# A change to a kernel

A Trainium2 kernel in raw Bass. Each change is traced through the code before it is run; then its result is given, and at the end why.

## The inputs

From the reference program:

~~~python
kernel_name = 'mk_lm_tower_d1_tok_ids1024_r4_69df43'
~~~

The reference program's inputs, by name, type and shape:

~~~text
x: int32 [32, 512]
L0_tok_W: float32 [256, 50257]
L0_attn_Win_f: float32 [1024, 256]
L0_attn_convw_f: float32 [512, 4]
L0_attn_convb_f: float32 [512]
L0_attn_Wx_f: float32 [80, 512]
L0_attn_Wdt_f: float32 [512, 16]
L0_attn_bdt_f: float32 [512]
L0_attn_Alog_f: float32 [512, 32]
L0_attn_Dp_f: float32 [512]
L0_attn_Wout_f: float32 [256, 512]
L0_attn_ln_g_f: float32 [256]
L0_attn_ln_b_f: float32 [256]
L0_attn_Win_b: float32 [1024, 256]
L0_attn_convw_b: float32 [512, 4]
L0_attn_convb_b: float32 [512]
L0_attn_Wx_b: float32 [80, 512]
L0_attn_Wdt_b: float32 [512, 16]
L0_attn_bdt_b: float32 [512]
L0_attn_Alog_b: float32 [512, 32]
L0_attn_Dp_b: float32 [512]
L0_attn_Wout_b: float32 [256, 512]
L0_attn_ln_g_b: float32 [256]
L0_attn_ln_b_b: float32 [256]
L0_attn_Wfuse: float32 [256, 512]
L0_attn_bfuse: float32 [256]
L0_ffn_ln1_weight: float32 [256]
L0_ffn_ln1_bias: float32 [256]
L0_ffn_ln2_weight: float32 [256]
L0_ffn_ln2_bias: float32 [256]
L0_ffn_qkv_weight: float32 [384, 256]
L0_ffn_proj_weight: float32 [256, 256]
L0_ffn_router_weight: float32 [256, 8]
L0_ffn_moe_w1: float32 [8, 256, 512]
L0_ffn_moe_w2: float32 [8, 512, 256]
~~~

## The kernel

This version passes the check below. Parts that the changes do not touch are left out, as marked.

~~~python
import numpy as np
from contextlib import ExitStack
import concourse.bass as bass
from concourse import mybir
F32 = mybir.dt.float32
F32R = mybir.dt.float32r
BF16 = mybir.dt.bfloat16
I32 = mybir.dt.int32
U32 = mybir.dt.uint32
ALU = mybir.AluOpType
ACT = mybir.ActivationFunctionType
AX_X = mybir.AxisListType.X
P = 128
DM = 256
# ... lines 15 to 24 left out
SEQ = 512
NSEQ = 32
TT = SEQ // P
# ... lines 28 to 34 left out
def mamba_stage(nc, tok_ids, table, w, h1_dram):
    ctx = ExitStack()
    with ctx:
        def sb(name, shape, dt=F32):
            return ctx.enter_context(nc.sbuf_tensor(name, shape, dt))
# ... lines 40 to 68 left out
        stats = sb("stats", [P, TT, 6])
        mv = sb("mv", [P, TT, 2])
# ... lines 71 to 107 left out
        S = {n: sem("m_" + n) for n in names}
# ... lines 109 to 118 left out
        def _(sp):
            for d in range(DIRS):
# ... lines 121 to 126 left out
                sp.dma_start(wout[d][:], k["Wout"].rearrange("(m p) e -> p m e", p=P)).then_inc(S["ld_w"], 16)
                sp.dma_start(wfus[d][:], k["Wfuse"].rearrange("(k p) e -> p k e", p=P)).then_inc(S["ld_w"], 16)
                sp.dma_start(convw[d][:], k["convw"].rearrange("(m p) e -> p m e", p=P)).then_inc(S["ld_w"], 16)
                sp.dma_start(amat[d][:], k["Alog"].rearrange("(m p) e -> p m e", p=P)).then_inc(S["ld_w"], 16)
                for dst, name in ((convb, "convb"), (bdt, "bdt"), (dp, "Dp"), (lng, "ln_g"), (lnb, "ln_b")):
                    sp.dma_start(dst[d][:], k[name]).then_inc(S["ld_w"], 16)
                if d == 0:
                    sp.dma_start(bfus[:], k["bfuse"]).then_inc(S["ld_w"], 16)
# ... lines 135 to 142 left out
            def store(s):
                sp.wait_ge(S["fin_ok"], TT * (2 * s + 2))
                dst = h1_dram[bass.ds(s * SEQ, SEQ), :].rearrange("(j p) c -> p j c", p=P)
                sp.dma_start(dst, h1o[:]).then_inc(S["h1_st"], 16)
# ... lines 147 to 179 left out
        def _(pool):
# ... lines 181 to 195 left out
            def gather(s):
# ... lines 197 to 200 left out
                pool.tensor_copy(idc[:], ids[:, bass.ds(s * TT, TT)]).then_inc(S["idc_ok"], 1)
# ... lines 202 to 206 left out
            def ln_scale(s):
                wait_apart(pool, S["st_ok"], s + 1)
                pool.tensor_scalar(r4[:], mv[:, :, 1], 1.0, EPS, ALU.mult, ALU.add).then_inc(S["lnv_ok"], 1)
# ... lines 210 to 216 left out
            def keep_residual(s):
# ... lines 218 to 221 left out
                pool.tensor_tensor(h0c[:, bass.ds(s % 2, 1)].squeeze(1), g[:],
                                   cvec[:].unsqueeze(1).to_broadcast([P, TT, DM]), ALU.add).then_inc(S["h0_ok"], 1)
            def scan_inputs(t, d):
                pool.wait_ge(S["bcast"], 16 * (t + 1))
                for m in range(MD):
                    pool.wait_ge(S["dt_ok"], t + 1)
                    pool.tensor_tensor(wk[:, m, :], v[:, m, :], uc[d][:, m, :], ALU.mult).then_inc(S["dtu_ok"], 1)
# ... lines 229 to 231 left out
                    pool.tensor_tensor(tp[:, m, :], wk[:, m, :], bb[d][:, 0, :], ALU.mult).then_inc(S["tp_ok"], 1)
# ... lines 233 to 255 left out
        def _(act):
            act.wait_ge(S["ld_w"], 16 * (13 * DIRS + 1))
# ... lines 258 to 299 left out
            def v_copy(t, d, tiles):
                for m in tiles:
# ... lines 302 to 306 left out
                    act.activation(v[:, m, :], pj[m][:], ACT.Identity, bias=bdt[d][:, m:m + 1]
                                   ).then_inc(S["v_ok"], 1)
# ... lines 309 to 403 left out
        def _(pe):
            mm = nc.tensor.matmul
            pe.wait_ge(S["c_tab"], 5)
            pe.wait_ge(S["ld_w"], 16 * (13 * DIRS + 1))
# ... lines 408 to 459 left out
            def state_sum(t):
# ... lines 461 to 465 left out
                mm(pss[:], smask0[:], bcp[:], start=True, stop=True).then_inc(S["s_ps"], 1)
# ... lines 467 to 525 left out
        def _(dve):
            tt, ts, stt = nc.vector.tensor_tensor, nc.vector.tensor_scalar, nc.vector.scalar_tensor_tensor
            dve.wait_ge(S["ld_w"], 16 * (13 * DIRS + 1))
# ... lines 529 to 534 left out
            for d in range(DIRS):
                nc.vector.tensor_reduce(almin[d][:], amat[d][:, :, 1:NS], AX_X, ALU.min).then_inc(S["prep_v"], 1)
                dve.wait_ge(S["prep_v"], 2 * d + 1)
                ts(amat[d][:], amat[d][:], ALOG_TOP, None, ALU.min).then_inc(S["prep_v"], 1)
            for d in range(DIRS):
                nc.vector.tensor_reduce(wmean[:, d, :], wout[d][:], AX_X, ALU.add).then_inc(S["prep_v"], 1)
            dve.wait_ge(S["prep_v"], 3 * DIRS)
            ts(wmean[:], wmean[:], 1.0 / DM, None, ALU.mult).then_inc(S["prep_v"], 1)
# ... lines 543 to 575 left out
            def xt_low(s):
                for k in range(KD):
                    dve.wait_ge(S["xt_ok"], KD * s + k + 1)
                    tt(xt[1][:, k, :], pj[k][:], xt[0][:, k, :].bitcast(F32), ALU.subtract).then_inc(S["xl_ok"], 1)
            def conv(t, d):
                for pair, n in ((0, 0), (0, 1), (0, 2), (1, 0), (1, 1), (1, 2)):
# ... lines 582 to 584 left out
                    for m in (2 * pair, 2 * pair + 1):
# ... lines 586 to 589 left out
                        stt(uc[d][:, m, to], pj[m][:, of], convw[d][:, m, tap:tap + 1], uc[d][:, m, to],
                            ALU.mult, ALU.add).then_inc(S["cv"], 1)
            def bc_product(t, d):
                dve.wait_ge(S["xd_ok"], t + 1)
                if not (isinstance(t, int) and t == 0):
                    dve.wait_ge(S["s_ps"], t)
                    dve.wait_ge(S["qd_ps"], t)
                tt(bcp[:], px[NS:2 * NS, :], xd[d][0:NS, :], ALU.mult).then_inc(S["bc_ok"], 1)
                nc.vector.tensor_reduce(xmax[2 * NS:NX, :], xd_rows(d), AX_X, ALU.max,
                                        apply_absolute_value=True).then_inc(S["xm_ok"], 1)
            def dead_test(t, d):
# ... lines 601 to 603 left out
                tt(dgt[:], alb[d][:], px[:, 0:MD], ALU.subtract).then_inc(S["gt_ok"], 1)
                dve.wait_ge(S["gt_ok"], 2 * t + 1)
                stt(dgt[:], dgt[:], DEAD_LOG, alok[d][:], ALU.is_gt, ALU.mult).then_inc(S["gt_ok"], 1)
            def dead_mask(t, d):
                dve.wait_ge(S["cnt_ps"], t + 1)
                nc.vector.tensor_reduce(dct[:], px[:, 8:8 + MD], AX_X, ALU.add).then_inc(S["fl_ok"], 1)
                dve.wait_ge(S["fl_ok"], 3 * t + 1)
                ts(dall[:], dct[:], DI - 0.5, None, ALU.is_gt).then_inc(S["fl_ok"], 1)
                ts(live[0:1, d:d + 1], dct[0:1, :], DI - 0.5, None, ALU.is_le).then_inc(S["fl_ok"], 1)
# ... lines 613 to 616 left out
            def softplus(t):
# ... lines 618 to 622 left out
                for h, mm in pairs():
                    dve.wait_ge(S["g_ok"], NP * t + h + 1)
                    tt(wk[:, mm, :], y[:, mm, :], wk[:, mm, :], ALU.subtract).then_inc(S["d0_ok"], 1)
            def softplus_end(t):
                dve.wait_ge(S["d0_ok"], NP * (t + 1))
                stt(v[:], v[:], 0.0, wk[:], ALU.max, ALU.add).then_inc(S["dt_ok"], 1)
# ... lines 629 to 635 left out
            def dead_part(t, d):
                dve.wait_ge(S["s_ps"], t + 1)
# ... lines 638 to 649 left out
            def more_states(t, d):
# ... lines 651 to 653 left out
                with dve.If(go > 0):
                    with dve.Fori(1, NS) as n:
# ... lines 656 to 659 left out
                        for m in range(MD):
                            at = MD * c + m + 1
                            dve.wait_ge(S["e_y"], at)
                            tt(eh, wk[:, m, :], bb[1 - d][:, 0, :], ALU.mult).then_inc(S["e_tp"], 1)
                            dve.wait_ge(S["e_tp"], at)
                            dve.wait_ge(S["e_da"], at)
                            nc.vector.tensor_tensor_scan(sq[:, 0, step], y[:, m, step], sq[:, 0, step], 0.0, ALU.mult, ALU.add
                                                         ).then_inc(S["e_h"], 1)
                            dve.wait_ge(S["e_h"], at + 1)
                            tt(eh, eh, bb[1 - d][:, 1, :], ALU.mult).then_inc(S["e_hc"], 1)
                            dve.wait_ge(S["e_hc"], at)
                            dve.wait_ge(S["q2_ok"], MD * (t + 1))
                            tt(qq[:, m, :], qq[:, m, :], eh, ALU.add).then_inc(S["e_y"], 1)
# ... lines 673 to 676 left out
            def sums(t):
                for h, mm in pairs():
                    dve.wait_ge(S["hc_ok"], t + 1)
                    dve.wait_ge(S["q2_ok"], MD * t + 2 * h + 2)
                    tt(tp[:, mm, :], tp[:, mm, :], qq[:, mm, :], ALU.add).then_inc(S["yv_ok"], 1)
            def gate(t, d):
# ... lines 683 to 685 left out
                for h, mm in pairs():
                    dve.wait_ge(S["yv_ok"], NP * t + h + 1)
                    tt(yz[:, mm, :], tp[:, mm, :], zs[d][:, mm, :], ALU.mult).then_inc(S["yz_ok"], 1)
            def finish(t, d, s_of):
# ... lines 690 to 692 left out
                elif not (isinstance(s_of, int) and s_of == 0):
# ... lines 694 to 696 left out
                for j in range(TT):
                    dve.wait_ge(S["f_ps"], 2 * t + j // 2 + 1)
                    src = h0c[:, bass.ds(s_of % 2, 1), j, :].squeeze(1)
                    dst = src if d == 0 else h1o[:, j, :]
                    stt(dst, po[j // 2][:, (j % 2) * DM:(j % 2 + 1) * DM], r3[:, j:j + 1], src,
                        ALU.mult, ALU.add).then_inc(S["fin_ok"], 1)
# ... lines 703 to 742 left out
NCH = 32
BB = 16
NG = 4
NQ = 4
HD = 16
S_A = 32
NE = 8
QK = NQ + NG + 1
QT = 3
BANKS = (2, 3, 0, 1)
AV_BANK = (0, 1, 3, 2)
V_BANK = (2, 3)
# ... lines 755 to 760 stand in the diff
PICKS = 14
ROUTES = 27
TABLES = 11 + NQ + 2 + 2 * NE + NQ
NT = NSEQ * SEQ // P
MASKED = -2.0 ** 127
def attention_stage(nc, w, h1_dram, out, xd_dram, both_all):
    ctx = ExitStack()
    with ctx:
        def sb(name, shape, dt=F32):
            return ctx.enter_context(nc.sbuf_tensor(name, shape, dt))
        wq = sb("a_wq", [P, KD, QT, P])
        wp = sb("a_wp", [P, 2, DM])
        wr = sb("a_wr", [P, KD, NE])
        lnw = sb("a_lnw", [P, 2, KD])
        lnb = sb("a_lnb", [P, 2, KD])
        ident = sb("a_ident", [P, P])
        cmask = sb("a_cmask", [P, S_A])
# ... lines 778 to 790 stand in the diff
        kb = sb("a_kb", [GD + S_A, BB, NG, S_A])
        vs = sb("a_vs", [P, BB, NG, S_A])
        vb = sb("a_vb", [P, BB, NG * HD])
        ss = sb("a_ss", [P, BB, NG, S_A])
        mx = sb("a_mx", [P, BB, NG])
        sm = sb("a_sm", [P, BB, NG])
# ... lines 797 to 803 stand in the diff
        st2 = sb("a_st2", [P, TT, 6])
        mv2 = sb("a_mv2", [P, TT, 2])
        ve2 = sb("a_ve2", [P, TT])
        rr2 = sb("a_rr2", [P, TT])
        x2t = sb("a_x2t", [P, KD, SEQ])
        lgc = sb("a_lgc", [P, TT, NE])
        expert = sb("a_expert", [P, NE])
        seen = sb("a_seen", [P, NE])
        ones = sb("a_ones", [P, P], BF16)
        before = sb("a_before", [P, P], BF16)
        top = sb("a_top", [P, TOP, TT])
        pick = [sb(f"a_pick{k}", [P, TT]) for k in range(TOP)]
# ... lines 816 to 821 left out
        rest = sb("a_rest", [P, TT, NE])
        hot = [sb(f"a_hot{k}", [P, TT, NE]) for k in range(TOP)]
        both = sb("a_both", [P, TT, NE], BF16)
        row = sb("a_row", [P, TT, NE])
        hrow = [sb(f"a_hrow{k}", [P, TT, NE]) for k in range(TOP)]
        dest = sb("a_dest", [P, TOP, TT])
        idx = sb("a_idx", [P, TOP, TT], I32)
# ... lines 829 to 835 stand in the diff
        block = ctx.enter_context(nc.Block())
        def wait_apart(eng, *waits):
            waits = [(s, v if isinstance(v, int) else eng.to_reg(v)) for s, v in waits]
            eng.wait_ge(S["c0"], 1)
            for semaphore, value in waits:
                if not (isinstance(value, int) and value <= 0):
                    eng.wait_ge(semaphore, value)
        def after(eng, name, value):
            if not (isinstance(value, int) and value <= 0):
                eng.wait_ge(S[name], value)
        h1_v = h1_dram.rearrange("(s b) c -> b s c", s=NSEQ)
        out_v = out[0:NSEQ * SEQ, :].rearrange("(s b) c -> b s c", s=NSEQ)
        @block.sync
        def _(sp):
            for dst, name in ((wq, "wq"), (wr, "wr")):
                src = w[name].rearrange("(k p) j e -> p k j e", p=P) if name == "wq" else \
                    w[name].rearrange("(k p) e -> p k e", p=P)
                sp.dma_start(dst[:], src).then_inc(S["ld_w"], 16)
# ... lines 854 to 886 stand in the diff
            pool.wait_ge(S["c0"], 1)
            done = 1
            for tile, value in ((ident, 0.0), (cmask, 0.0), (vmask, 0.0), (gmask, 1.0)):
                pool.memset(tile[:], value).then_inc(S["c0"], 1)
                done += 1
                pool.wait_ge(S["c0"], done)
            pool.affine_select(out=gmask[:], in_=gmask[:], compare_op=ALU.is_ge, fill=0.0, base=0,
                               pattern=[[-HD, NG]], channel_multiplier=1).then_inc(S["c0"], 1)
            pool.wait_ge(S["c0"], done + 1)
            pool.affine_select(out=gmask[:], in_=gmask[:], compare_op=ALU.is_ge, fill=0.0, base=HD - 1,
                               pattern=[[HD, NG]], channel_multiplier=-1).then_inc(S["c0"], 1)
            pool.wait_ge(S["c0"], done + 2)
            done += 2
            pool.affine_select(out=ident[:], in_=ident[:], compare_op=ALU.not_equal, fill=1.0, base=0,
                               pattern=[[-1, P]], channel_multiplier=1).then_inc(S["c0"], 1)
            pool.wait_ge(S["c0"], done + 1)
            done += 1
            rows = slice(GD, GD + S_A)
            pool.affine_select(out=cmask[rows, :], in_=cmask[rows, :], compare_op=ALU.is_ge, fill=MASKED, base=0,
                               pattern=[[-1, S_A]], channel_multiplier=1).then_inc(S["c0"], 1)
            pool.wait_ge(S["c0"], done + 1)
            for n, (tile, of) in enumerate(((kb, cmask[rows, :]), (qt, ident[rows, rows]))):
                pool.tensor_copy(tile[rows].rearrange("p b g t -> p (b g) t"),
                                 of.unsqueeze(1).to_broadcast([S_A, BB * NG, S_A])).then_inc(S["c0"], 1)
                pool.wait_ge(S["c0"], done + 2 + n)
            done += 3
            for q in range(NQ):
                pool.memset(vmask[S_A * q:S_A * (q + 1), HD * q:HD * (q + 1)], 1.0).then_inc(S["c0"], 1)
                done += 1
                pool.wait_ge(S["c0"], done)
            pool.memset(ones[:], 1.0).then_inc(S["c0"], 1)
            pool.wait_ge(S["c0"], done + 1)
            pool.affine_select(out=before[:], in_=ones[:], compare_op=ALU.is_gt, fill=0.0, base=0,
                               pattern=[[1, P]], channel_multiplier=-1).then_inc(S["c0"], 1)
            pool.wait_ge(S["c0"], done + 2)
            done += 2
            for e in range(NE):
                pool.memset(expert[:, e:e + 1], float(e)).then_inc(S["c0"], 1)
                pool.wait_ge(S["c0"], done + 1)
                pool.memset(seen[:, e:e + 1], float(e * X_ROWS)).then_inc(S["c0"], 1)
                pool.wait_ge(S["c0"], done + 2)
                done += 2
            for q in range(NQ):
                pool.iota(token[S_A * q:S_A * (q + 1), :], [[4, TT]], base=q - BB, channel_multiplier=SEQ,
                          allow_small_or_imprecise_dtypes=True).then_inc(S["c0"], 1)
                pool.wait_ge(S["c0"], done + 1)
                done += 1
            assert done == TABLES
            def scales1(c):
                wait_apart(pool, (S["st1"], 2 * c + 2), (S["core_ok"], TT * c))
                pool.tensor_scalar(ve[:, 0, :], mv[:, :, 1], 1.0, EPS, ALU.mult, ALU.add).then_inc(S["rq1"], 1)
                pool.tensor_scalar(ve[:, 1, :], mv[:, :, 1], 1.0 + EPS, EPS * EPS, ALU.mult, ALU.add
                                   ).then_inc(S["rq1"], 1)
                pool.wait_ge(S["rq1"], 3 * c + 2)
                pool.tensor_tensor(rs1[:], ve[:], nh[:].unsqueeze(1).to_broadcast([P, 2, TT]), ALU.pow
                                   ).then_inc(S["rq1"], 1)
            def scales2(c):
                wait_apart(pool, (S["st2"], 2 * c + 2), (S["x2_ok"], TT * c))
                pool.tensor_scalar(ve2[:], mv2[:, :, 1], 1.0, EPS, ALU.mult, ALU.add).then_inc(S["ve2"], 1)
# ... lines 946 to 948 left out
                return tile[:, 4 * i:4 * i + 4, :].unsqueeze(3).to_broadcast([P, 4, NG, S_A])
            def normalise(c):
                for n, i in enumerate(BANKS):
                    pool.wait_ge(S["rc_ok"], 4 * c + n + 1)
                    pool.tensor_tensor(ss[:, 4 * i:4 * i + 4], ss[:, 4 * i:4 * i + 4], per_row(rs, i),
                                       ALU.mult).then_inc(S["p_ok"], 1)
# ... lines 955 to 961 stand in the diff
                    for k in range(TOP):
                        pool.indirect_dma_start(out=xd_dram, out_offset=bass.IndirectOffsetOnAxis(
                            ap=idx[:, k, j:j + 1].bitcast(U32), axis=0), in_=xs[p][:, j, :], in_offset=None
                            ).then_inc(S["scat"], 16)
            scales1(0)
            scales1(1)
            def slot(c, p):
                if not (isinstance(c, int) and c == 0):
# ... lines 970 to 976 stand in the diff
            slot(1, 1)
            for h in range(1, NCH // 2):
                slot(2 * h, 0)
                slot(2 * h + 1, 1)
            scales2(NCH - 1)
            base(NCH - 1)
            send(NCH - 2, 0)
            send(NCH - 1, 1)
            pool.wait_ge(S["scat"], 16 * TT * TOP * NCH)
        @block.scalar
        def _(act):
            act.wait_ge(S["ld_w"], 16 * 5)
            def lt_copy(c):
                for k in range(KD):
                    act.wait_ge(S["t1_ps"], KD * c + k + 1)
                    act.activation(lt[:, k, :], B[k][:], ACT.Identity, bias=lnb[:, 0, k:k + 1],
                                   scale=lnw[:, 0, k:k + 1]).then_inc(S["lt_ok"], 1)
            def q_copy(c, q):
                act.wait_ge(S["qk_ps"], QT * c + q // 2 + 1)
                after(act, "s_ps", 4 * c)
                rows = slice(GD * (q % 2), GD * (q % 2 + 1))
                act.activation(qt[0:GD, :, q, :], B[q // 2][rows, :].rearrange("p (b s) -> p b s", b=BB), ACT.Copy
                               ).then_inc(S["qk_ok"], 1)
            def k_copy(c):
                act.wait_ge(S["qk_ps"], QT * (c + 1))
                after(act, "s_ps", 4 * c)
                for g in range(NG):
                    act.activation(kb[0:GD, :, g, :], B[2][0:GD, :].rearrange("p (b s) -> p b s", b=BB), ACT.Copy,
                                   scale=gmask[:, g:g + 1]).then_inc(S["qk_ok"], 1)
            def vs_copy(c):
                act.wait_ge(S["qk_ps"], QT * (c + 1))
                after(act, "v_ps", 2 * c)
                each = B[2][GD:P, :].rearrange("p (b s) -> p b s", b=BB).unsqueeze(2)
                act.activation(vs[GD:P], each.to_broadcast([GD, BB, NG, S_A]), ACT.Copy).then_inc(S["qk_ok"], 1)
# ... lines 1011 to 1015 left out
            def pt_copy(c):
                for n, i in enumerate(BANKS):
                    act.wait_ge(S["pt_ps"], 4 * c + n + 1)
                    after(act, "av_ps", 4 * c)
                    act.activation(pt[:, 4 * i:4 * i + 4, :], A[i][:].rearrange("p (b n) -> p b n", b=4), ACT.Copy
                                   ).then_inc(S["pt_ok"], 1)
            def ao_copy(c):
                for n, i in enumerate(BANKS):
                    act.wait_ge(S["av_ps"], 4 * c + n + 1)
                    after(act, "pr_ps", 2 * c)
                    src = B[AV_BANK[n]][0:GD, :].rearrange("p (b q s) -> p q b s", b=4, q=NQ)
                    for h in range(2):
                        dst = ao[GD * h:GD * (h + 1), :, i * P:(i + 1) * P].rearrange("p q (b s) -> p q b s", b=4)
                        act.activation(dst, src[:, 2 * h:2 * h + 2], ACT.Copy).then_inc(S["ao_ok"], 1)
            def x2t_copy(c):
                for k in range(KD):
                    act.wait_ge(S["t2_ps"], KD * c + k + 1)
                    after(act, "lg_ps", c)
# ... lines 1034 to 1038 left out
            act.wait_ge(S["c0"], TABLES)
            lt_copy(0)
            for q in range(NQ):
                q_copy(0, q)
            k_copy(0)
            vs_copy(0)
            lt_copy(1)
            def slot(c):
                exp(c, 0)
# ... lines 1048 to 1065 stand in the diff
                slot(2 * h)
                slot(2 * h + 1)
            x2t_copy(NCH - 1)
            second_odds(NCH - 2)
            second_odds(NCH - 1)
        @block.tensor
        def _(pe):
            mm = nc.tensor.matmul
# ... lines 1074 to 1080 stand in the diff
                    if k == 0:
                        after(pe, "ao_ok", 8 * (c - 1))
                        after(pe, "qk_ok", QK * c)
                    for j in range(TT):
                        i = nc.tensor.transpose(B[k][:, j * P:(j + 1) * P], core[:, j, k * P:(k + 1) * P], ident[:])
                    i.then_inc(S["t1_ps"], 1)
            def qk(c):
                pe.wait_ge(S["lt_ok"], KD * (c + 1))
                for t in range(QT):
                    if t == 2:
                        after(pe, "v_ok", 2 * c - 1)
                    for k in range(KD):
                        i = mm(B[t][:], wq[:, k, t, :], lt[:, k, :], start=(k == 0), stop=(k == KD - 1))
                    i.then_inc(S["qk_ps"], 1)
            def turn_v(c):
                for i in range(2):
# ... lines 1097 to 1100 left out
                    n.then_inc(S["v_ps"], 1)
            def scores(c):
                pe.wait_ge(S["qk_ok"], QK * (c + 1))
                after(pe, "pt_ok", 4 * c)
                for n, i in enumerate(BANKS):
                    if n == 2:
                        after(pe, "hh_ok", 2 * c)
# ... lines 1108 to 1110 left out
                    o.then_inc(S["s_ps"], 1)
            def turn_p(c):
                for n, i in enumerate(BANKS):
                    pe.wait_ge(S["p_ok"], 4 * c + n + 1)
                    if n < KD:
                        after(pe, "x2t_ok", KD * (c - 1) + n + 1)
                    for b in range(4):
                        o = nc.tensor.transpose(A[i][:, b * P:(b + 1) * P],
                                                ss[:, 4 * i + b, :, :].rearrange("p g t -> p (g t)"), ident[:])
                    o.then_inc(S["pt_ps"], 1)
            def products(c):
                for n, i in enumerate(BANKS):
# ... lines 1123 to 1134 stand in the diff
                        o = mm(B[AV_BANK[n]][0:GD, b * P:(b + 1) * P], vb[:, 4 * i + b, :], pt[:, 4 * i + b, :],
                               start=True, stop=True)
                    o.then_inc(S["av_ps"], 1)
            def project(c):
                for n, j in enumerate(BANKS):
                    pe.wait_ge(S["ao_ok"], 8 * c + 2 * n + 2)
                    for q in range(2):
# ... lines 1142 to 1154 left out
            def router(c):
                pe.wait_ge(S["x2t_ok"], KD * (c + 1))
                pe.wait_ge(S["v_ok"], 2 * values_before(c, 1))
# ... lines 1158 to 1162 left out
            def ranks(c):
                pe.wait_ge(S["rt"], ROUTES * c + PICKS)
                pe.wait_ge(S["v_ok"], 2 * values_before(c, 2))
# ... lines 1166 to 1168 left out
                        n = mm(out, ones[:], both[:, i, :], start=(i == 0), stop=(j == TT and i == TT - 1))
                    if j < TT:
                        n = mm(out, before[:], both[:, j, :], start=(j == 0), stop=True)
                n.then_inc(S["rk_ps"], 1)
            turn1(0)
            qk(0)
            turn1(1)
# ... lines 1176 to 1182 stand in the diff
                        ranks(c - 2)
                    router(c - 1)
# ... lines 1185 to 1191 stand in the diff
                slot(2 * h, 0)
                slot(2 * h + 1, 1)
            turn2(NCH - 1, 1, True)
            ranks(NCH - 2)
            router(NCH - 1)
            pe.wait_ge(S["lg_ok"], NCH)
            pe.wait_ge(S["rt"], ROUTES * (NCH - 2) + PICKS + 2)
            ranks(NCH - 1)
        @block.vector
        def _(dve):
            tt, ts, stt = nc.vector.tensor_tensor, nc.vector.tensor_scalar, nc.vector.scalar_tensor_tensor
# ... lines 1203 to 1209 stand in the diff
                    i = nc.vector.bn_aggr(mv[:, j, :], stats[:, j, :])
                i.then_inc(S["st1"], 1)
            def normalise(c):
                dve.wait_ge(S["st1"], 2 * c + 2)
                cols = bass.ds(c * TT, TT)
                nc.vector.tensor_copy(mean[:, cols], mv[:, :, 0])
                dve.wait_ge(S["rq1"], 3 * c + 3)
# ... lines 1217 to 1223 stand in the diff
                    dve.wait_ge(S["v_ps"], 2 * c + i + 1)
                    after(dve, "av_ps", 4 * c)
                    tt(vb[:, 8 * i:8 * i + 8, :], B[V_BANK[i]][:].rearrange("p (b n) -> p b n", b=8),
                       vmask[:].unsqueeze(1).to_broadcast([P, 8, NG * HD]), ALU.mult).then_inc(S["v_ok"], 1)
            def less_max(c, banks):
                for n in banks:
                    i = BANKS[n]
                    each = A[i][:].rearrange("p (b g t) -> p b g t", b=4, g=NG)
                    dve.wait_ge(S["s_ps"], 4 * c + n + 1)
                    nc.vector.tensor_reduce(mx[:, 4 * i:4 * i + 4, :], each, AX_X, ALU.max).then_inc(S["mx_ok"], 1)
                    dve.wait_ge(S["mx_ok"], 4 * c + n + 1)
                    after(dve, "pt_ps", 4 * c)
                    tt(ss[:, 4 * i:4 * i + 4], each,
                       mx[:, 4 * i:4 * i + 4, :].unsqueeze(3).to_broadcast([P, 4, NG, S_A]), ALU.subtract
                       ).then_inc(S["sub_ok"], 1)
            def sums(c):
                for n, i in enumerate(BANKS):
                    dve.wait_ge(S["ex_ok"], 4 * c + n + 1)
                    nc.vector.tensor_reduce(sm[:, 4 * i:4 * i + 4, :], ss[:, 4 * i:4 * i + 4], AX_X, ALU.add
                                            ).then_inc(S["su_ok"], 1)
# ... lines 1244 to 1253 stand in the diff
                    dve.wait_ge(S["pr_ps"], 2 * c + n + 1)
                    dve.wait_ge(S["fi_ok"], TT * (c + 1))
                    after(dve, "bs_ok", c)
                    tt(hh[:, 2 * i:2 * i + 2, :], A[i][:].rearrange("p (j e) -> p j e", j=2),
                       fi[:, 2 * i:2 * i + 2, :], ALU.add).then_inc(S["hh_ok"], 1)
            def stats2(c):
                for n, j in enumerate(BANKS):
                    dve.wait_ge(S["hh_ok"], 2 * c + n // 2 + 1)
                    i = nc.vector.bn_stats(st2[:, j, :], hh[:, j, :])
# ... lines 1263 to 1267 left out
            def normalise2(c, p):
                dve.wait_ge(S["rr2"], c + 1)
                if not (isinstance(c, int) and c < 2):
                    dve.wait_ge(S["t2_ps"], KD * (c - 1))
                    dve.wait_ge(S["scat"], 16 * TT * TOP * (c - 1))
                for j in range(TT):
                    ts(xs[p][:, j, 0:DM], hh[:, j, :], mv2[:, j, 0:1], rr2[:, j:j + 1], ALU.subtract, ALU.mult
# ... lines 1275 to 1285 left out
            def pick_experts(c):
                dve.wait_ge(S["lg_ok"], c + 1)
                after(dve, "od_ok", c)
                n = 0
                for k in range(TOP):
# ... lines 1291 to 1295 left out
                    stt(flag[:], flag[:], float(NE), per_expert(expert), ALU.mult, ALU.add).then_inc(S["rt"], 1)
# ... lines 1297 to 1301 left out
                    if k == 0:
                        stt(rest[:], hot[0][:], MASKED, lgc[:], ALU.mult, ALU.add).then_inc(S["rt"], 1)
                        dve.wait_ge(S["rt"], ROUTES * c + n + 6)
                    n += 6
                tt(both[:], hot[0][:], hot[1][:], ALU.add).then_inc(S["rt"], 1)
                tt(both_all[:, bass.ds(c * TT, TT), :], hot[0][:], hot[1][:], ALU.add).then_inc(S["rt"], 1)
                tt(gap[:], top[:, 1, :], top[:, 0, :], ALU.subtract).then_inc(S["rt"], 1)
            def next_rows(c):
                dve.wait_ge(S["rk_ps"], c + 1)
                tt(row[:], B[3][:, TT * NE:2 * TT * NE].rearrange("p (j e) -> p j e", j=TT), per_expert(seen), ALU.add
                   ).then_inc(S["rt"], 1)
                dve.wait_ge(S["rt"], ROUTES * c + PICKS + 1)
                tt(seen[:], seen[:], B[3][:, 2 * TT * NE:(2 * TT + 1) * NE], ALU.add).then_inc(S["rt"], 1)
            def place(c, p):
                at = ROUTES * c + PICKS
                for k in range(TOP):
                    tt(hrow[k][:], hot[k][:], row[:], ALU.mult).then_inc(S["rt"], 1)
                dve.wait_ge(S["od_ok"], c + 1)
                ts(whole[:], odds[:], 1.0, None, ALU.add).then_inc(S["rt"], 1)
                for k in range(TOP):
                    dve.wait_ge(S["rt"], at + 3 + k)
                    nc.vector.tensor_reduce(dest[:, k, :], hrow[k][:], AX_X, ALU.add).then_inc(S["rt"], 1)
                dve.wait_ge(S["rt"], at + 5)
                nc.vector.reciprocal(first[:], whole[:]).then_inc(S["rt"], 1)
                ts(token[:], token[:], float(BB), None, ALU.add).then_inc(S["rt"], 1)
                dve.wait_ge(S["rt"], at + 7)
                after(dve, "scat", 16 * TT * TOP * c)
                nc.vector.tensor_copy(idx[:], dest[:]).then_inc(S["rt"], 1)
                dve.wait_ge(S["rt"], at + 8)
                tt(xs[p][:, :, SECOND], odds[:], first[:], ALU.mult).then_inc(S["rt"], 1)
# ... lines 1332 to 1335 left out
                tt(xs[p][:, :, AHEAD], first[:], xs[p][:, :, SECOND], ALU.subtract).then_inc(S["rt"], 1)
                dve.wait_ge(S["rt"], at + 13)
            dve.wait_ge(S["c0"], TABLES)
            stats1(0)
            normalise(0)
            stats1(1)
            normalise(1)
            def slot(c, p):
                first = isinstance(c, int) and c == 0
                if not first:
                    add_projection(c - 1)
                    stats2(c - 1)
                less_max(c, (0, 1))
                v_copy(c)
                if not first:
                    normalise2(c - 1, 1 - p)
                less_max(c, (2, 3))
                sums(c)
                if not first:
                    keep_logits(c - 1)
# ... lines 1356 to 1366 stand in the diff
                slot(2 * h, 0)
                slot(2 * h + 1, 1)
            add_projection(NCH - 1)
            stats2(NCH - 1)
            normalise2(NCH - 1, 1)
            keep_logits(NCH - 1)
            next_rows(NCH - 2)
            place(NCH - 2, 0)
            pick_experts(NCH - 1)
            next_rows(NCH - 1)
            place(NCH - 1, 1)
# ... lines 1378 to 1380 left out
CAP = -(-NSEQ * SEQ * TOP * 5 // (NE * 4))
HALF = 256
HT = HALF // P
MAX_PAIRS = NSEQ * SEQ // PAIR
def routing_stage(nc, both_all, expert, kept, plan):
    ctx = ExitStack()
    with ctx:
        def sb(name, shape, dt=F32):
            return ctx.enter_context(nc.sbuf_tensor(name, shape, dt))
# ... lines 1390 to 1408 left out
        S = {n: ctx.enter_context(nc.semaphore("r_" + n)) for n in "tab rows seq tot_ok counted few_ok kept_ps".split()}
        block = ctx.enter_context(nc.Block())
        @block.gpsimd
        def _(pool):
# ... lines 1413 to 1421 left out
            for q in range(4):
                rows = slice(S_A * q, S_A * (q + 1))
                for g in range(4):
                    cols = slice(S_A * g, S_A * (g + 1))
                    pool.tensor_copy(same[rows, cols], ident[rows, rows]).then_inc(S["tab"], 1)
                    n += 1
                    pool.wait_ge(S["tab"], n)
                    if q >= g:
                        pool.tensor_scalar(later[rows, cols], ident[rows, rows], -1.0, None, ALU.mult
# ... lines 1431 to 1433 left out
                    pool.affine_select(out=below[rows, cols], in_=ones[rows, cols], compare_op=ALU.is_gt, fill=0.0,
# ... lines 1435 to 1439 left out
        def _(pe):
            pe.wait_ge(S["tab"], TABLES_R)
            flat = both_all[:].rearrange("p t e -> p (t e)")
            for i in range(2):
                cols = slice(SEQ * i, SEQ * (i + 1))
                nc.tensor.matmul(ps_same[i][:], same[:], flat[:, cols], start=True, stop=True)
                nc.tensor.matmul(ps_part[i][:], later[:], flat[:, cols], start=True, stop=True)
# ... lines 1447 to 1452 left out
        def _(dve):
            tt, ts = nc.vector.tensor_tensor, nc.vector.tensor_scalar
# ... lines 1455 to 1474 left out
            for i in range(2):
                part = ps_part[i][:].rearrange("p (t e) -> p t e", e=NE)
                rows = rank[:, half * i:half * (i + 1), :]
                tt(rows, rows, part, ALU.add).then_inc(S["seq"], 1)
                n += 1
            dve.wait_ge(S["seq"], n)
            tt(rank[:], rank[:], ps_base[:, 0, :].unsqueeze(1).to_broadcast(block_shape), ALU.add).then_inc(S["seq"], 1)
            n += 1
            dve.wait_ge(S["seq"], n)
            ts(inside[:], rank[:], CAP - 0.5, None, ALU.is_lt).then_inc(S["seq"], 1)
# ... lines 1485 to 1491 left out
            tt(planf[:, 1, :], ps_base[0:1, 1, :], row0[0:1, :], ALU.add).then_inc(S["seq"], 1)
            n += 2
            dve.wait_ge(S["seq"], n)
            nc.vector.tensor_reduce(turns[:], over[:], AX_X, ALU.add).then_inc(S["seq"], 1)
            n += 1
            dve.wait_ge(S["seq"], n)
            ts(planf[:, 0, :], turns[0:1, :], 1.0, None, ALU.add).then_inc(S["seq"], 1)
# ... lines 1499 to 1503 left out
            ts(kept[:], ps_kept[:], -0.5, None, ALU.add).then_inc(S["seq"], 1)
# ... lines 1505 to 1507 left out
def expert_stage(nc, w1_dram, w2_dram, lnw_dram, xd_dram, out, plan, expert, kept):
    ctx = ExitStack()
    with ctx:
        def sb(name, shape, dt=F32):
            return ctx.enter_context(nc.sbuf_tensor(name, shape, dt))
# ... lines 1513 to 1524 left out
        slot = [sb(f"e_slot{i}", [P, HT, XW - DM]) for i in range(2)]
        part = [sb(f"e_part{i}", [P, HT]) for i in range(2)]
        share = [sb(f"e_share{i}", [P, HT]) for i in range(2)]
        to = [sb(f"e_to{i}", [P, HT], I32) for i in range(2)]
# ... lines 1529 to 1534 left out
        S = {n: ctx.enter_context(nc.semaphore("e_" + n)) for n in names}
        block = ctx.enter_context(nc.Block())
        def wait_apart(eng, *waits):
            waits = [(S[s], v if isinstance(v, int) else eng.to_reg(v)) for s, v in waits]
            eng.wait_ge(S["c0"], 1)
# ... lines 1540 to 1576 left out
        def _(pool):
# ... lines 1578 to 1581 left out
            pool.memset(ident[:], 0.0).then_inc(S["c0"], 1)
            pool.wait_ge(S["c0"], 1)
            pool.affine_select(out=ident[:], in_=ident[:], compare_op=ALU.not_equal, fill=1.0, base=0,
                               pattern=[[-1, P]], channel_multiplier=1).then_inc(S["c0"], 1)
            for n in range(2):
                pool.dma_start(ln[:, n, :], lnw_dram[:, n, :]).then_inc(S[f"st{n}"], 16)
            def split_weights(e, i):
                wait_apart(pool, ("ld_w", 32 * e + 32))
# ... lines 1590 to 1595 left out
            def load_weights(e):
                pool.dma_start(w1s[:], w1_dram[bass.ds(e * DM, DM), :].rearrange("(k p) f -> p k f", p=P)
                               ).then_inc(S["ld_w"], 16)
                pool.dma_start(w2s[:], w2_dram[bass.ds(e * FF, FF), :].rearrange("(m p) c -> p m c", p=P)
                               ).then_inc(S["ld_w"], 16)
# ... lines 1601 to 1612 left out
            def turn(pair, i, c, q):
                for n in range(2):
                    pool.wait_ge(S["y_ok"], HT * (2 * q + n + 3))
                    wait_apart(pool, ("to_ok", 2 * q + n + 1))
                    for j in range(HT):
                        pool.indirect_dma_start(out=out, out_offset=bass.IndirectOffsetOnAxis(
                            ap=to[n][:, j:j + 1].bitcast(U32), axis=0), in_=y[n][:, j, :], in_offset=None,
                            compute_op=ALU.add).then_inc(S[f"st{n}"], 16)
            q = experts(pool, "e_pool", turn, weights)
            wait_apart(pool, ("st0", 16 * HT * q + 16), ("st1", 16 * HT * q + 16))
            pool.wait_ge(S["ld_w"], 32 * (NE + 2))
        @block.tensor
        def _(pe):
# ... lines 1626 to 1629 left out
            pe.wait_ge(S["c0"], 2)
# ... lines 1631 to 1697 left out
        def _(dve):
            tt, ts, stt = nc.vector.tensor_tensor, nc.vector.tensor_scalar, nc.vector.scalar_tensor_tensor
# ... lines 1700 to 1703 left out
            def keep_slots(q, n):
                dve.wait_ge(S[f"ld_x{n}"], 16 * q + 16)
                nc.vector.tensor_copy(slot[n][:], x[n][:, :, DM:XW]).then_inc(S["slot_ok"], 1)
            def shares(q, n, e):
                dve.wait_ge(S["slot_ok"], 2 * q + n + 3)
                dve.wait_ge(S[f"st{n}"], 16 * HT * q + 16)
                nc.vector.tensor_copy(to[n][:], slot[n][:, :, TOKEN - DM]).then_inc(S["to_ok"], 1)
                stt(part[n][:], slot[n][:, :, FIRST - DM], expert[:, bass.ds(e, 1)], slot[n][:, :, AHEAD - DM],
                    ALU.is_equal, ALU.mult).then_inc(S["part_ok"], 1)
                dve.wait_ge(S["part_ok"], 4 * q + 2 * n + 1)
                tt(part[n][:], part[n][:], slot[n][:, :, SECOND - DM], ALU.add).then_inc(S["part_ok"], 1)
# ... lines 1715 to 1717 left out
            def split_x(q, n, first=False):
# ... lines 1719 to 1723 left out
                tt(xt[n][1][:], xf[:], xt[n][0][:].bitcast(F32), ALU.subtract).then_inc(S["xt_ok"], 1)
# ... lines 1725 to 1735 left out
            def y_out(q, n):
                dve.wait_ge(S["f2_ps"], 2 * q + n + 3)
                dve.wait_ge(S["share_ok"], 2 * q + n + 1)
                for j in range(HT):
                    ts(y[n][:, j, :], p2[n][:, j, :], share[n][:, j:j + 1], None, ALU.mult).then_inc(S["y_ok"], 1)
# ... lines 1741 to 1752 left out
def build(nc, h, out):
    h1_dram = nc.dram_tensor("h1_rows", [NSEQ * SEQ, DM], F32).ap()
# ... lines 1755 to 1801 left out
def kernel(**inputs):
# ... lines 1803 to 1812 left out
    results = _run(nc, [{"in_" + k: v for k, v in arrays.items()}], core_ids=[0]).results
    return np.asarray(results[0]["out"])[:NSEQ * SEQ].reshape(NSEQ, SEQ, DM)
~~~

## The check

Each version is built for the chip and then run in the instruction-level simulator with its race detector on. The run must end, and the outputs must be finite and agree with the reference within bounds. A version can fail by a data race, a semaphore race, a deadlock, NaN or inf, wrong values, a read of memory that it has not written, or a refusal by the build. The simulator fills memory that was never written with NaN and refuses most reads of bytes that still belong to an earlier tile.

## Change 1, to the kernel above

~~~diff
--- before.py
+++ after.py
@@ -755,6 +755,7 @@
 GD = NG * HD
 TOP = 2
 PAIR = 512
+RING = 4
 X_ROWS = NSEQ * SEQ + PAIR
 XW = DM + 4
 TOKEN, FIRST, AHEAD, SECOND = DM, DM + 1, DM + 2, DM + 3
@@ -778,13 +779,13 @@
         vmask = sb("a_vmask", [P, NG * HD])
         gmask = sb("a_gmask", [GD, NG])
         nh = sb("a_nh", [P, TT])
-        h1 = sb("a_h1", [P, TT, DM])
+        h1 = [sb(f"a_h1{i}", [P, TT, DM]) for i in range(RING)]
         stats = sb("a_stats", [P, TT, 6])
         mv = sb("a_mv", [P, TT, 2])
         ve = sb("a_ve", [P, 2, TT])
         rs1 = sb("a_rs1", [P, 2, TT])
-        mean = sb("a_mean", [P, (NCH + 2) * TT])
-        r1 = sb("a_r1", [P, (NCH + 2) * TT])
+        mean = sb("a_mean", [P, NCH * TT])
+        r1 = sb("a_r1", [P, NCH * TT])
         core = sb("a_core", [P, TT, DM])
         lt = sb("a_lt", [P, KD, SEQ])
         qt = sb("a_qt", [GD + S_A, BB, NQ, S_A])
@@ -797,7 +798,6 @@
         rs = sb("a_rs", [P, BB, NG])
         pt = sb("a_pt", [P, BB, P])
         ao = sb("a_ao", [P, 2, SEQ])
-        hb = sb("a_hb", [P, TT, DM])
         fi = sb("a_fi", [P, TT, DM])
         hh = sb("a_hh", [P, TT, DM])
         bs = sb("a_bs", [P, TT, DM])
@@ -829,7 +829,7 @@
         xs = [sb(f"a_xs{i}", [P, TT, XW]) for i in range(2)]
         A = [ctx.enter_context(nc.psum_tensor(f"a_pa{i}", [P, SEQ], F32)) for i in range(4)]
         B = [ctx.enter_context(nc.psum_tensor(f"a_pb{i}", [P, SEQ], F32)) for i in range(4)]
-        names = """c0 ld_w ld_h ld_hb st1 rq1 core_ok t1_ps lt_ok qk_ps qk_ok v_ps v_ok s_ps mx_ok
+        names = """c0 ld_w ld_h st1 rq1 core_ok t1_ps lt_ok qk_ps qk_ok v_ps v_ok s_ps mx_ok
           sub_ok ex_ok su_ok rc_ok p_ok pt_ps pt_ok av_ps ao_ok pr_ps fi_ok hh_ok bs_ok st2 ve2 rr2 x2_ok t2_ps x2t_ok
           lg_ps lg_ok st_b rt rk_ps od_ok scat""".split()
         S = {n: ctx.enter_context(nc.semaphore("a_" + n)) for n in names}
@@ -854,33 +854,27 @@
             sp.dma_start(wp[:], w["wp"]).then_inc(S["ld_w"], 16)
             sp.dma_start(lnw[:], w["lnw"]).then_inc(S["ld_w"], 16)
             sp.dma_start(lnb[:], w["lnb"]).then_inc(S["ld_w"], 16)
-            def load(dst, c, name):
-                b0 = (c * BB) % SEQ
+            def load(c):
                 for j in range(TT):
-                    sp.dma_start(dst[:, j, :], h1_v[bass.ds(b0 + 4 * j, 4), :, :]).then_inc(S[name], 16)
-            load(h1, 0, "ld_h")
-            sp.wait_ge(S["core_ok"], TT)
-            load(h1, 1, "ld_h")
+                    sp.dma_start(h1[c % RING][:, j, :], h1_v[bass.ds(c * BB + 4 * j, 4), :, :]).then_inc(S["ld_h"], 16)
             def results(c):
-                sp.wait_ge(S["bs_ok"], c + 1)
-                b0 = c * BB
                 for j in range(TT):
-                    sp.dma_start(out_v[bass.ds(b0 + 4 * j, 4), :, :], bs[:, j, :]).then_inc(S["st_b"], 16)
+                    sp.dma_start(out_v[bass.ds(c * BB + 4 * j, 4), :, :], bs[:, j, :]).then_inc(S["st_b"], 16)
             def slot(c):
-                sp.wait_ge(S["core_ok"], TT * (c + 2))
-                load(h1, c + 2, "ld_h")
-                after(sp, "bs_ok", c)
-                load(hb, c, "ld_hb")
-                if not (isinstance(c, int) and c == 0):
+                if c > 0:
+                    sp.wait_ge(S["bs_ok"], c)
+                if c > 2:
+                    sp.wait_ge(S["scat"], 16 * TT * TOP * (c - 2))
+                if c + RING - 1 < NCH:
+                    load(c + RING - 1)
+                if c > 0:
                     results(c - 1)
-            slot(0)
-            slot(1)
-            for h in range(1, NCH // 2):
-                slot(2 * h)
-                slot(2 * h + 1)
-            results(NCH - 1)
+            for c in range(RING - 1):
+                load(c)
+            for c in range(NCH + 1):
+                slot(c)
             sp.wait_ge(S["st_b"], 16 * TT * NCH)
-            sp.wait_ge(S["ld_h"], 16 * TT * (NCH + 2))
+            sp.wait_ge(S["ld_h"], 16 * TT * NCH)
         @block.gpsimd
         def _(pool):
             pool.memset(nh[:], -0.5).then_inc(S["c0"], 1)
@@ -955,7 +949,7 @@
             def base(c):
                 pool.wait_ge(S["hh_ok"], 2 * (c + 1))
                 after(pool, "st_b", 16 * TT * c)
-                pool.tensor_tensor(bs[:], hh[:], hb[:], ALU.add).then_inc(S["bs_ok"], 1)
+                pool.tensor_tensor(bs[:], hh[:], h1[c % RING][:], ALU.add).then_inc(S["bs_ok"], 1)
             def send(c, p):
                 wait_apart(pool, (S["rt"], ROUTES * (c + 1)))
                 for j in range(TT):
@@ -970,7 +964,8 @@
                     scales2(c - 1)
                     base(c - 1)
                 normalise(c)
-                scales1(c + 2)
+                if c + 2 < NCH:
+                    scales1(c + 2)
                 if not (isinstance(c, int) and c < 2):
                     send(c - 2, p)
             slot(0, 0)
@@ -1048,18 +1043,22 @@
                 exp(c, 1)
                 if not (isinstance(c, int) and c < 2):
                     second_odds(c - 2)
-                for q in range(NQ):
-                    q_copy(c + 1, q)
+                if c + 1 < NCH:
+                    for q in range(NQ):
+                        q_copy(c + 1, q)
                 exp(c, 2)
                 exp(c, 3)
                 if not (isinstance(c, int) and c == 0):
                     x2t_copy(c - 1)
-                k_copy(c + 1)
+                if c + 1 < NCH:
+                    k_copy(c + 1)
                 pt_copy(c)
-                vs_copy(c + 1)
+                if c + 1 < NCH:
+                    vs_copy(c + 1)
                 ao_copy(c)
-                act.wait_ge(S["qk_ps"], QT * (c + 2))
-                lt_copy(c + 2)
+                if c + 2 < NCH:
+                    act.wait_ge(S["qk_ps"], QT * (c + 2))
+                    lt_copy(c + 2)
             slot(0)
             slot(1)
             for h in range(1, NCH // 2):
@@ -1074,7 +1073,7 @@
             pe.wait_ge(S["ld_w"], 16 * 5)
             pe.wait_ge(S["c0"], TABLES)
             def values_before(c, ahead):
-                return min(c + ahead + 1, NCH) if isinstance(c, int) else c + ahead + 1
+                return min(c + ahead + 1, NCH)
             def turn1(c):
                 pe.wait_ge(S["core_ok"], TT * (c + 1))
                 for k in range(KD):
@@ -1123,12 +1122,13 @@
                     if n == 0:
                         pe.wait_ge(S["v_ok"], 2 * (c + 1))
                     if n < 2:
-                        pe.wait_ge(S["qk_ok"], QK * (c + 1) + 2 * n + 2)
+                        if c + 1 < NCH:
+                            pe.wait_ge(S["qk_ok"], QK * (c + 1) + 2 * n + 2)
                     elif n == 2:
                         after(pe, "lg_ok", c)
                         if not (isinstance(c, int) and c < 2):
                             pe.wait_ge(S["rt"], ROUTES * (c - 2) + PICKS + 2)
-                    else:
+                    elif c + 1 < NCH:
                         pe.wait_ge(S["qk_ok"], QK * (c + 2))
                     pe.wait_ge(S["pt_ok"], 4 * c + n + 1)
                     for b in range(4):
@@ -1176,7 +1176,8 @@
             def slot(c, p):
                 scores(c)
                 turn_v(c)
-                qk(c + 1)
+                if c + 1 < NCH:
+                    qk(c + 1)
                 if not (isinstance(c, int) and c == 0):
                     turn2(c - 1, 1 - p)
                     if not (isinstance(c, int) and c < 2):
@@ -1185,7 +1186,8 @@
                 turn_p(c)
                 products(c)
                 project(c)
-                turn1(c + 2)
+                if c + 2 < NCH:
+                    turn1(c + 2)
             slot(0, 0)
             slot(1, 1)
             for h in range(1, NCH // 2):
@@ -1203,7 +1205,7 @@
             def stats1(c):
                 dve.wait_ge(S["ld_h"], 16 * TT * (c + 1))
                 for j in range(TT):
-                    i = nc.vector.bn_stats(stats[:, j, :], h1[:, j, :])
+                    i = nc.vector.bn_stats(stats[:, j, :], h1[c % RING][:, j, :])
                 i.then_inc(S["st1"], 1)
                 wait_apart(dve, (S["st1"], 2 * c + 1))
                 for j in range(TT):
@@ -1217,7 +1219,7 @@
                 nc.vector.tensor_copy(r1[:, cols], rs1[:, 0, :])
                 after(dve, "t1_ps", KD * c)
                 for j in range(TT):
-                    ts(core[:, j, :], h1[:, j, :], mv[:, j, 0:1], rs1[:, 1, j:j + 1], ALU.subtract, ALU.mult
+                    ts(core[:, j, :], h1[c % RING][:, j, :], mv[:, j, 0:1], rs1[:, 1, j:j + 1], ALU.subtract, ALU.mult
                        ).then_inc(S["core_ok"], 1)
             def v_copy(c):
                 for i in range(2):
@@ -1244,10 +1246,9 @@
                     dve.wait_ge(S["su_ok"], 4 * c + n + 1)
                     nc.vector.reciprocal(rs[:, 4 * i:4 * i + 4, :], sm[:, 4 * i:4 * i + 4, :]).then_inc(S["rc_ok"], 1)
             def first_input(c):
-                dve.wait_ge(S["ld_hb"], 16 * TT * (c + 1))
                 cols = c * TT
                 for j in range(TT):
-                    ts(fi[:, j, :], hb[:, j, :], mean[:, bass.ds(cols + j, 1)], r1[:, bass.ds(cols + j, 1)],
+                    ts(fi[:, j, :], h1[c % RING][:, j, :], mean[:, bass.ds(cols + j, 1)], r1[:, bass.ds(cols + j, 1)],
                        ALU.subtract, ALU.mult).then_inc(S["fi_ok"], 1)
             def add_projection(c):
                 for n, i in enumerate((1, 0)):
@@ -1356,11 +1357,13 @@
                     if not (isinstance(c, int) and c < 2):
                         next_rows(c - 2)
                         place(c - 2, p)
-                stats1(c + 2)
+                if c + 2 < NCH:
+                    stats1(c + 2)
                 first_input(c)
                 if not first:
                     pick_experts(c - 1)
-                normalise(c + 2)
+                if c + 2 < NCH:
+                    normalise(c + 2)
             slot(0, 0)
             slot(1, 1)
             for h in range(1, NCH // 2):
~~~

### Trace

1. The diff, hunk by hunk.
- Adds `RING = 4`.
- `h1` becomes four buffers `a_h1{i}` of [P, TT, DM]; `mean`, `r1` shrink to `NCH * TT` columns.
- `hb` is removed.
- Semaphore `ld_hb` is removed.
- SP: `load(c)` writes `h1[c % RING]` on `ld_h`; three loads up front; `slot(c)` waits on `bs_ok`, `scat`, then loads chunk c+3 and stores chunk c-1; the `core_ok` waits before loads go; the last `ld_h` wait is `16 * TT * NCH`.
- Pool `base` reads `h1[c % RING]`.
- Pool `scales1(c + 2)` is guarded by `c + 2 < NCH`.
- ACT `q_copy`, `k_copy`, `vs_copy`, `lt_copy` and a `qk_ps` wait are guarded.
- `values_before` loses its non-integer branch.
- PE `products`: the `qk_ok` waits are guarded.
- PE `qk(c + 1)` guarded.
- PE `turn1(c + 2)` guarded.
- DVE `stats1` reads `h1[c % RING]`.
- DVE `normalise` reads `h1[c % RING]`.
- DVE `first_input` reads `h1[c % RING]` and loses the `ld_hb` wait.
- DVE `stats1(c + 2)`, `normalise(c + 2)` guarded.

2. Constants. TT = 512 // 128 = 4, NCH = 32, BB = 16, TOP = 2. One `load` is four DMAs of 16 each, 64 on `ld_h`. All loops of the attention stage that give c are Python `range`, so c is an integer and `h1[c % RING]` picks a list entry at build time. The largest source index is c = 31, j = 3: 496 + 12 + 4 = 512, the extent of `b` in `h1_v`.

3. Space. Each buffer is 4 × 256 × 4 = 4096 bytes a partition. Before: `h1` and `hb`, 8 KiB. After: 16 KiB. Growth is 8 KiB less 64 bytes; some allocations are left out, so the total cannot be formed.

4. `ld_h` in the passing version. `load(h1, 0)` ran alone; `sp.wait_ge(S["core_ok"], TT)` stood before load 1, and `sp.wait_ge(S["core_ok"], TT * (c + 2))` before load c+2. `core_ok` reaches TT(c+1) in `normalise(c)`, which follows `stats1(c)` and its wait `dve.wait_ge(S["ld_h"], 16 * TT * (c + 1))`. So each wait on `ld_h` had passed before the next load was issued, and only one set of increments could meet it.

5. `ld_h` after the change. `for c in range(RING - 1): load(c)` issues loads 0, 1, 2 with no wait. `slot(0)` skips both waits (`c > 0`, `c > 2` false) and issues `load(3)`. Sixteen DMAs are in flight on one semaphore, totalling 256. `stats1(0)` waits for `ld_h >= 64`. Is 64 met only by the four DMAs into `h1[0]`? No line makes it so: any mix of increments from the sixteen reaches 64. The Trainium skill, "DMA: Bandwidth & Descriptors", states that HWDGE completion is not FIFO per issuing engine, and that with two DMAs in flight on one semaphore the later one's early completions can fill the count before the earlier one has landed. The same page says that a DMA on k < 16 engines gets 16 − k added at issue. The DRAM side has a slowest dimension of 4 (`bass.ds(..., 4)`); if the instruction carries it so, k is at most 4 and each DMA adds 12 at once, so six issues pass 64 with nothing landed. The finding does not need that detail: the wait for 64 can be met by different increments. This is a semaphore race at the first `ld_h` wait of the attention stage.

6. Its consequence. `bn_stats(stats[:, j, :], h1[0][:, j, :])` then reads bytes whose DMA is not known to be complete. That unordered read follows from the ambiguous wait and comes after it in DVE order. `stats1(1)` waits for 128 out of 256 and has the same fault.

7. Middle trip, c = 10. SP waits `bs_ok >= 10` and `scat >= 128 × 8`, then issues `load(13)`. DVE `stats1(12)` in its slot 10 waits `ld_h >= 832`. `bs_ok >= 10` needs `base(9)`, which needs `hh_ok >= 20` from `add_projection(9)`, at the head of DVE slot 10, before `stats1(12)`. `scat >= 1024` is `send(7)`, after `place(7)` in DVE slot 9. Neither lies after `stats1(12)`, so load 13's increments are unordered with the wait for load 12. The race recurs on the middle trips.

8. Ring reuse. `load(c + 3)` overwrites slot (c − 1) % 4. Its readers are `stats1(c-1)`, `normalise(c-1)`, `first_input(c-1)` and `base(c-1)`. `sp.wait_ge(S["bs_ok"], c)` covers `base(c-1)`. That instruction waited `hh_ok >= 2c`, and `add_projection(c-1)` waited `fi_ok >= TT * c`, covering `first_input(c-1)`. `normalise(c-1)` feeds `core_ok`, `turn1`, and the chain to `pr_ps`, which `add_projection` also waits on. The overwrite is closed by the `bs_ok` wait.

9. Stores. `results(c - 1)` follows `bs_ok >= c`, the old value. `base(c)` waits `st_b >= 64c` before rewriting `bs`; the next store is issued only after `bs_ok >= c + 1`, so that count is unambiguous. `slot(32)` waits `bs_ok >= 32`, `scat >= 128 × 30`, and stores chunk 31.

10. The new `scat` wait. For c = 3 SP waits 128, from `send(0)` in Pool slot 2, which needs `place(0)` in DVE slot 2; that precedes `stats1(4)` and needs loads up to 3 only. Pool slot 2 also runs `scales1(4)` first, needing load 4 from SP slot 1, issued after `bs_ok >= 1`. `base(3)` in Pool slot 4 needs `results(2)` in SP slot 3, behind `send(0)` two Pool slots earlier. No cycle forms. `send(1)` is issued only after `place(1)`, which itself waits `scat >= 128`; SP's wait is not ordered before those increments, a lesser point met much later than step 5.

11. Tail guards. `scales1`, `stats1`, `normalise`, `turn1`, `lt_copy` run for 0 to 31; `qk` and the copies for 0 to 31. `qk_ok` ends at 9 × 32 = 288; `scores(31)` waits 288, `products(30)` waits `QK * 32`, and `products(31)` skips. `mean` columns end at 31 × 4 + 4 = 128, the new size. In `products(31)` the banks B[0], B[1], B[2] were last read by the copies of chunk 31 (covered by `scores(31)`), and no `turn1(32)` or `qk(32)` exists; `v_ok >= 64` covers the reads of B[2], B[3] by `v_copy(31)`. The final `ld_h` total is 32 × 64, as waited.

12. Weighing. Ring reuse, stores and tail counts close on printed lines. The fault that stands is the shared `ld_h` with four loads issued unordered against a wait for the first, present on every schedule at `stats1(0)`. The unordered read of `h1[0]` is its result and ranks second. The version is expected to fail with a semaphore race on `ld_h`.

Verdict before the run: it fails with a semaphore race (chance of passing: 6 in 100).

### Result

The version failed with a semaphore race.

~~~text
SemaphoreRace: DVE (I-12543) waits for semaphore $170 a_ld_h >= 64, which can be met by SP (I-3524) (incremented it to 16), SP (I-3525) (incremented it to 32), SP (I-3526) (incremented it to 48), SP (I-3527) (incremented it to 64) and also by SP (I-3536) (incremented it to 208), SP (I-3537) (incremented it to 224), SP (I-3538) (incremented it to 240), SP (I-3539) (incremented it to 256): on hardware the wait may pass after either.
~~~

## Trying a fix

Step 5 found this: `a_ld_h >= 64` is `stats1(0)`; increments to 16 through 64 are `load(0)`, those to 208 through 256 are `load(3)`, which `slot(0)` issues without a wait. A repair can count each ring buffer on its own semaphore, which also mends step 7's middle trips while keeping the loads ahead.

~~~diff
--- before.py
+++ after.py
@@ -830,5 +830,5 @@
         A = [ctx.enter_context(nc.psum_tensor(f"a_pa{i}", [P, SEQ], F32)) for i in range(4)]
         B = [ctx.enter_context(nc.psum_tensor(f"a_pb{i}", [P, SEQ], F32)) for i in range(4)]
-        names = """c0 ld_w ld_h st1 rq1 core_ok t1_ps lt_ok qk_ps qk_ok v_ps v_ok s_ps mx_ok
+        names = """c0 ld_w ld_h0 ld_h1 ld_h2 ld_h3 st1 rq1 core_ok t1_ps lt_ok qk_ps qk_ok v_ps v_ok s_ps mx_ok
           sub_ok ex_ok su_ok rc_ok p_ok pt_ps pt_ok av_ps ao_ok pr_ps fi_ok hh_ok bs_ok st2 ve2 rr2 x2_ok t2_ps x2t_ok
           lg_ps lg_ok st_b rt rk_ps od_ok scat""".split()
@@ -857,5 +857,6 @@
             def load(c):
                 for j in range(TT):
-                    sp.dma_start(h1[c % RING][:, j, :], h1_v[bass.ds(c * BB + 4 * j, 4), :, :]).then_inc(S["ld_h"], 16)
+                    sp.dma_start(h1[c % RING][:, j, :], h1_v[bass.ds(c * BB + 4 * j, 4), :, :]
+                                 ).then_inc(S[f"ld_h{c % RING}"], 16)
             def results(c):
                 for j in range(TT):
@@ -875,5 +876,6 @@
                 slot(c)
             sp.wait_ge(S["st_b"], 16 * TT * NCH)
-            sp.wait_ge(S["ld_h"], 16 * TT * NCH)
+            for i in range(RING):
+                sp.wait_ge(S[f"ld_h{i}"], 16 * TT * (NCH // RING))
         @block.gpsimd
         def _(pool):
@@ -1204,5 +1206,5 @@
             tt, ts, stt = nc.vector.tensor_tensor, nc.vector.tensor_scalar, nc.vector.scalar_tensor_tensor
             def stats1(c):
-                dve.wait_ge(S["ld_h"], 16 * TT * (c + 1))
+                dve.wait_ge(S[f"ld_h{c % RING}"], 16 * TT * (c // RING + 1))
                 for j in range(TT):
                     i = nc.vector.bn_stats(stats[:, j, :], h1[c % RING][:, j, :])
~~~

`load(c + 4)`, the next on a buffer's semaphore, follows `bs_ok >= c + 1`, hence `base(c)` and the wait in `stats1(c)`. Each final count is 64 × 8 = 512. Three more semaphores are needed; the message's number 170 suggests room. The `scat` wait looks safe, because `place(c)` waits for all earlier sends before `send(c)`. The main remaining risk is a tail fault in left-out lines such as `turn2`. Chance of passing: 85 in 100.

The patched version passed the check.

The pass confirms that one semaphore per ring buffer removes the race on `ld_h`; the patched version was not run on a chip. It cures the fault, adds no wait between loads and gives up nothing of the change: the ring, the early loads and the tail guards stay. It costs three more semaphores than the failing version, which the build accepted. No other printed place needs the same mend. The hunks were only run together.

## Why change 1 failed

The deciding rule is in the Trainium skill, "DMA: Bandwidth & Descriptors": DMAs in flight on one semaphore can fill each other's count, so a wait for only part of their total does not name the slot that landed, unless the loads that it does not count are ordered after the wait or after the increments that it counts. Before the change one semaphore was enough, because `sp.wait_ge(S["core_ok"], TT)` and `TT * (c + 2)` stood before each further load.

A chip could be harmed: that page reports stale reads in one trn2 test program with this pattern, so `bn_stats` could read `h1[0]` before it lands (not run).

The trace in hindsight. Step 5 decided it. One clause of step 11 is false: the copies of chunk 31 are not the last readers of B[0], B[1] and B[2] before `products(31)`. `ao_copy(30)` reads those banks later in ACT slot 30. The tail is still closed there, because `project(30)` waits `ao_ok` up to 8 × 31 ahead of `products(31)` in the PE order.

Step 5's aside on k ≤ 4 was a flagged guess; the message counts whole steps of 16 and does not test it. Step 3 left the space total open; the build went through, which settles it. Steps 8 and 11 leaned partly on left-out lines (`project`, `scores`). The unordered read of step 6 and the recurrence of step 7 go with the repair.

Step 10's doubt, SP's `scat` wait against `send(1)`, is answered by the wait it names: `place(1)` waits `scat >= 128` before `send(1)` can be issued, so only `send(0)` can meet SP's wait. The patched version keeps these lines, and the checker accepted them.

To carry over. When a single load buffer becomes a ring and the waits before each load are dropped, count the DMAs in flight on the load semaphore at each consumer's wait. If a load that the wait does not count can add to it, and that load is ordered neither after the wait nor after the increments that the wait counts, the count does not name the slot that landed.
